# A change to a kernel

A Trainium2 kernel in raw Bass. Each change is traced through the code before it is run; then its result is given, and at the end why.

## The inputs

From the reference program:

~~~python
kernel_name = 'mk_perceiver_d1_seqx_r4_887c45'
~~~

The reference program's inputs, by name, type and shape:

~~~text
x: float32 [16, 64, 1024]
ctx_1024: float32 [16, 1601, 256]
mask_SxS2_ff0: float32 [64, 1601]
L0_attn_w_gate: float32 [2752, 1024]
L0_attn_w_up: float32 [2752, 1024]
L0_attn_w_down: float32 [1024, 2752]
L0_ffn_router_w: float32 [8, 1024]
L0_ffn_router_b: float32 [8]
L0_ffn_A: float32 [8, 16, 1024]
L0_ffn_Bm: float32 [8, 1024, 16]
~~~

## The kernel

This version passes the check below. Parts that the changes do not touch are left out, as marked.

~~~python
from contextlib import ExitStack
import numpy as np
import concourse.bass as bass
import concourse.mybir as mybir
F32 = mybir.dt.float32
F32R = mybir.dt.float32r
BF16 = mybir.dt.bfloat16
I32 = mybir.dt.int32
ALU = mybir.AluOpType
ACT = mybir.ActivationFunctionType
AX = mybir.AxisListType
B, S, D = 16, 64, 1024
T, HD = 1601, 32
NH, NG = 32, 8
I = 2752
# ... lines 16 to 18 left out
P = 128
TILES = TOK // P
DK = D // P
# ... lines 22 to 26 left out
TC = (T + P - 1) // P
# ... lines 28 to 30 left out
NJ = 344
NCH = I // NJ
IC = (I + P - 1) // P
ILAST = I - (IC - 1) * P
GROUP = 4
def identity(pool, tile, done, base=0):
# ... lines 37 to 50 left out
    def sem(name):
        sems.append(nc.alloc_semaphore(f"{phase}_{name}"))
        return sems[-1]
# ... lines 54 to 56 left out
        sem = places(nc, ctx, name)[2]
# ... lines 58 to 78 left out
        for to, of in halves or [(out, x)]:
# ... lines 80 to 84 left out
def query_stacks(nc, x, qstack):
    with ExitStack() as ctx:
        sb, ps, sem = places(nc, ctx, "queries")
# ... lines 88 to 92 left out
        BLK = NH // 4
        bank = [ps(f"qT{i}", [P, 512]) for i in range(BLK)]
# ... lines 95 to 174 left out
def attention(nc, x, ctx_nat, ctx_t, mask, qstack, shifts, x1):
    with ExitStack() as ctx:
        sb, ps, sem = places(nc, ctx, "attn")
# ... lines 178 to 226 left out
        exp_done = sem("exp_done")
        pv_done = sem("pv_done")
# ... lines 229 to 354 left out
        def _(dve):
# ... lines 356 to 384 left out
            def normalise(n, b, u, p):
# ... lines 386 to 394 left out
                for h in range(2):
                    half = slice(h * S, (h + 1) * S)
# ... lines 397 to 454 left out
        def _(pe):
# ... lines 456 to 489 left out
            def weigh(n, u, k):
                p, c = k // TC, k % TC
                pe.wait_ge(exp_done, n * STEPS + k + 2)
# ... lines 493 to 500 left out
                last.then_inc(pv_done, 1)
# ... lines 502 to 536 left out
def fast(nc, x, ctx_nat, ctx_t, mask, x1, w_gate, w_up_t, w_down, s, sk, u_t, router_wt, router_b, a_t, b_t, all_bad, out):
    with ExitStack() as ctx:
        sb, ps, sem = places(nc, ctx, "fast")
# ... lines 540 to 542 left out
        PAIR_BUFS = 2
        HALF = 2 * 512
        PER = TC
        ASTEPS = B * PER
# ... lines 547 to 562 left out
        outside = sb("outside", [P, 1], F32)
# ... lines 564 to 568 left out
        bank = [psum[:, i, :] for i in range(8)]
        ln1 = LayerNorm(nc, ctx, "fast_ln1")
        ln2 = LayerNorm(nc, ctx, "fast_ln2")
        ROUNDS = 7
# ... lines 573 to 585 stand in the diff
        iota = sb("iota", [P, 8], F32)
        total = sb("total", [P, TILES], F32)
        cut = sb("cut", [P, ROUNDS, TILES], F32)
        off = sb("off", [P, ROUNDS, TILES], F32)
# ... lines 590 to 600 left out
        ZW, UW, TW = DK * TOK, DK * P, 3 * P
        KW, VW = 2 * T + 6, TC * NG * HD
        Z_HI, Z_LO = 0, ZW
        KEYS = [Z_LO, Z_LO + KW + VW + TILES * D]
        XRES = Z_LO + KW + VW
        WIDE = Z_LO + ZW
        THIN = WIDE + 5 * I
# ... lines 608 to 611 left out
        PAIR = OD + 512
        WEIGHTS = PAIR + PAIR_BUFS * 4 * 256
# ... lines 614 to 622 left out
        def at(name, start, shape, dt=F32):
            return nc.alloc_sbuf_tensor_at("fast_" + name, [P] + shape, dt, offset=base + 4 * start)
# ... lines 625 to 633 left out
        probs = at("probs", PROBS, [RING, 2 * HALF])
        mask_s = probs[0:S, 0:1, :].rearrange("s r n -> s (r n)")[:, 0:T]
# ... lines 636 to 642 stand in the diff
        u_hi = [at(f"u_hi{j}", WEIGHTS + NW + UW * (2 + j), [DK, P], F32R) for j in range(2)]
        u_lo = [at(f"u_lo{j}", WEIGHTS + (NW + UW * 4) * (1 - j), [DK, P], F32R) for j in range(2)]
        u_out = [at(f"u_out{j}", OUT + 512 * j, [512]) for j in range(OUTS)]
        d_raw = [at(f"d_raw{j}", WEIGHTS + 3 * NW - 384 + D * j, [D]) for j in range(2)] + [at("d_raw2", WEIGHTS + NW + 2 * UW, [D])]
        d_hi = [at(f"d_hi{j}", WEIGHTS + 3 * NW - 384 + D * (2 + j), [D], F32R) for j in range(2)] + [
            at("d_hi2", WEIGHTS + NW, [D], F32R)]
        d_lo = [at("d_lo0", WEIGHTS + 3 * NW - 384 + D * 4, [D], F32R), at("d_lo1", WEIGHTS + UW, [D], F32R),
                at("d_lo2", WEIGHTS + NW + UW, [D], F32R)]
        xin = [at(f"xin{t}", Z_LO + D * t, [D]) for t in range(TILES)]
        z3 = [at(f"z3_{j}", Z_HI + D * j, [D]) for j in range(ZS)]
# ... lines 653 to 659 stand in the diff
        sx = at("sx", WIDE + 4 * I, [I])[:, :]
        t_sk = [at(f"t_sk{j}", THIN + 3 * BW * j, [3, BW]) for j in range(2)] + [
            at("t_sk2", Z_HI + D * (ZS + 3) + DK * (E + ER), [3, BW])]
# ... lines 663 to 681 left out
        settled = sb("settled", [P, TILES], F32)
        good = sb("good", [P, 1], F32)
        bad = sb("bad", [P, 1], F32)
        ln3 = LayerNorm(nc, ctx, "ffn_ln3")
        iota_ready = sem("iota_ready")
        z_ready = sem("z_ready")
# ... lines 688 to 694 stand in the diff
        g_copied = sem("g_copied")
        s_stored = [sem(f"s_stored{j}") for j in range(2)]
# ... lines 697 to 702 left out
        mag_full = [sem(f"mag_full{j}") for j in range(MAGS)]
# ... lines 704 to 706 left out
        step = sem("step")
# ... lines 708 to 737 left out
        bad_ready = sem("bad_ready")
# ... lines 739 to 741 left out
        before = lambda gi: sum(len(g) for g in GROUPS[:gi])
        steps = [0]
# ... lines 744 to 757 left out
        exp_done = sem("exp_done")
        paired = sem("paired")
        pv_done = sem("pv_done")
# ... lines 761 to 775 left out
        key_rows = lambda p: TLAST if p == LAST else P
        def pairs_before(g):
# ... lines 778 to 794 stand in the diff
        ZT_AT = {49: 0, 51: 1, 53: 2, 55: 3, 57: 4, 59: 5}
        ROUTE_AT = {48: 0, 50: 1, 52: 2, 54: 3, 56: 4, 58: 5}
# ... lines 797 to 800 left out
        TURN_HW_AT = {60: 0, 62: 1, 64: 2}
# ... lines 802 to 808 stand in the diff
            return {3: 6, 4: 7, 5: 2, 6: 6, 7: 7}.get(t, 4)
        def out_banks(t):
            return {3: (4, 5), 4: (0, 1), 5: (2, 3), 6: (4, 5), 7: (0, 1)}.get(t, (4, 5))
        def z_banks(t):
            return {6: (0, 1), 7: (2, 3)}.get(t, (4, 5))
# ... lines 814 to 816 left out
        def load_v(sp, b):
            v = ctx_nat[b:b + 1]
            sp.dma_start(vraw[b % BUFS][:, 0:TC - 1, :],
# ... lines 820 to 834 stand in the diff
                sp.dma_start(u_raw[f % 2][:, :, 0:rows(f)], w_up_t[:, :, f * P:f * P + rows(f)]
# ... lines 836 to 842 left out
            def load_mag(t):
                if t >= MAGS:
                    sp.wait_ge(kept, t - MAGS + 1)
                sp.dma_start(mag[t % MAGS], s[t * P:(t + 1) * P, :]).then_inc(mag_full[t % MAGS], 16)
            def load_sx(t):
                if t >= 1:
                    sp.wait_ge(sk_stored, 16 * t)
                sp.dma_start(sx, s[t * P:(t + 1) * P, :]).then_inc(sx_full, 16)
            def store_sk(t):
                sp.wait_ge(kept, t + 1)
                sp.dma_start(sk[t * P:(t + 1) * P, :], sx).then_inc(sk_stored, 16)
# ... lines 854 to 869 left out
            for t in range(TILES):
                sp.dma_start(xres[:, t, :], x[t * P:(t + 1) * P, :]).then_inc(x_full[t], 16)
                if t == 1:
                    load_k(sp, 0)
# ... lines 874 to 884 stand in the diff
                    sp.wait_ge(pv_done, (b + 1) * PER)
                    load_v(sp, b + BUFS)
                if b >= 4 and b % 2 == 0:
# ... lines 888 to 914 stand in the diff
                store_up(f)
            sp.wait_ge(u_done, 2 * IC)
            load_down(2)
            for n in range(STEPS):
                if n + DS < STEPS:
# ... lines 920 to 931 stand in the diff
                    sp.dma_start(aw[:, :, E:E + ER], a_t).then_inc(mix_full, 16)
# ... lines 933 to 937 left out
        def _(pool):
# ... lines 939 to 951 left out
            def add_residual(t):
                pool.wait_ge(o_normed, t + 1)
                pool.tensor_tensor(xres[:, t, :], xo[:, t % 2, :], xres[:, t, :], ALU.add).then_inc(x_added, 1)
            def add_pair(g):
# ... lines 956 to 958 left out
                pool.wait_ge(exp_done, 2 * g + 2)
                if n >= PAIR_BUFS:
                    pool.wait_ge(den_done, n + 1 - PAIR_BUFS)
                both = probs[:, g % RING, :].rearrange("p (h c q) -> p h c q", h=4, c=2)
# ... lines 963 to 974 stand in the diff
                add_pair(g)
                if g % PER == LAST and g // PER < 3:
                    split_first(g // PER)
                if g >= SCALE_AT and (g - SCALE_AT) % (2 * PER) == 0:
                    scale_output((g - SCALE_AT) // (2 * PER))
                if g >= RESIDUAL_AT and (g - RESIDUAL_AT) % (2 * PER) == 0:
                    add_residual((g - RESIDUAL_AT) // (2 * PER))
# ... lines 982 to 996 stand in the diff
                if f >= 2:
# ... lines 998 to 1000 left out
                pool.tensor_tensor(u_lo[j][:, :, 0:r], u_raw[j][:, :, 0:r], u_hi[j][:, :, 0:r].bitcast(F32),
                                   ALU.subtract).then_inc(u_lo_done, 1)
            for n in range(STEPS):
# ... lines 1004 to 1011 left out
                pool.tensor_tensor(d_lo[j][0:r, :], d_raw[j][0:r, :], d_hi[j][0:r, :].bitcast(F32),
                                   ALU.subtract).then_inc(d_lo_done, 1)
        @block.vector
        def _(dve):
            def prepare_mask():
                dve.wait_ge(mask_full, 16)
                dve.tensor_reduce(row_most[:, :], mask_s, AX.X, ALU.max).then_inc(mask_step, 1)
                dve.wait_ge(mask_step, 1)
                dve.tensor_scalar(mask_s, mask_s, row_most[:, 0:1], None, ALU.subtract).then_inc(mask_step, 1)
# ... lines 1021 to 1046 left out
            def add_mask(g, hp):
# ... lines 1048 to 1051 left out
                if h >= SLOTS:
                    dve.wait_ge(exp_done, h + 1 - SLOTS)
# ... lines 1054 to 1062 left out
                dve.tensor_tensor(into, of, m, ALU.add).then_inc(mask_added, 1)
# ... lines 1064 to 1071 left out
            def done(last):
                last.then_inc(step, 1)
                steps[0] += 1
# ... lines 1075 to 1079 left out
            def take_z_low(t, h):
                dve.wait_ge(z_hi_done, 2 * t + h + 1)
                ks, ts = slice(4 * h, 4 * h + 4), slice(t * P, (t + 1) * P)
# ... lines 1083 to 1099 left out
            dve.tensor_reduce(outside[:, :], inside[:, :], AX.X, ALU.min).then_inc(checked, 1)
            dve.wait_ge(checked, 3)
            dve.wait_ge(mask_step, 4)
            dve.tensor_tensor(outside[0:S, :], outside[0:S, :], row_inside[:, :], ALU.mult).then_inc(checked, 1)
            dve.wait_ge(checked, 4)
            dve.tensor_scalar(outside[:, :], outside[:, :], -1.0, 1.0, ALU.mult, ALU.add).then_inc(checked, 1)
            dve.wait_ge(checked, 5)
            def guess(p):
                dve.wait_ge(mag_ready, 2 * p + 2)
                if p >= 1:
                    dve.wait_ge(kept, 2 * p)
                dve.tensor_scalar(cut[:, 0, 2 * p:2 * p + 2], total[:, 2 * p:2 * p + 2], START / I, None,
                                  ALU.mult).then_inc(cut_ready, 1)
            def search(p, r):
                a, b = 2 * p, 2 * p + 1
                both = slice(a, b + 1)
                dve.wait_ge(cut_ready, p * ROUNDS + r + 1)
                if r == ROUNDS - 1:
                    dve.wait_ge(summed, (p + 1) * (ROUNDS - 1))
                for t in (a,) if r < ROUNDS - 1 else (a, b):
                    done(dve.tensor_scalar(below[0], mag[t % MAGS], cut[:, r, t:t + 1], None, ALU.is_lt, ALU.add,
                                           accum_out=count[:, t:t + 1]))
                    dve.wait_ge(step, steps[0])
                if r == ROUNDS - 1:
                    done(dve.tensor_scalar(off[:, r, both], count[:, both], -AIM, None, ALU.add))
                    dve.wait_ge(step, steps[0])
                    return
                dve.tensor_scalar(off[:, r, a:a + 1], count[:, a:a + 1], -AIM, None, ALU.add)
                dve.wait_ge(summed, p * (ROUNDS - 1) + r + 1)
                done(dve.tensor_scalar(off[:, r, b:b + 1], count[:, b:b + 1], 0.5, I / 2 - AIM, ALU.mult, ALU.add))
                f = off[:, r, both]
                dve.wait_ge(step, steps[0])
                if r == 0:
                    done(dve.scalar_tensor_tensor(da[:, :], f, SLOPE / I, total[:, both], ALU.mult, ALU.mult))
                else:
                    dve.tensor_tensor(db[:, :], cut[:, r, both], cut[:, r - 1, both], ALU.subtract)
                    done(dve.tensor_tensor(da[:, :], f, off[:, r - 1, both], ALU.subtract))
                    dve.wait_ge(step, steps[0])
                    done(dve.scalar_tensor_tensor(da[:, :], da[:, :], 0.0, da[:, :], ALU.is_equal, ALU.add))
                    dve.wait_ge(step, steps[0])
                    done(dve.reciprocal(da[:, :], da[:, :]))
                    dve.wait_ge(step, steps[0])
                    done(dve.tensor_tensor(da[:, :], da[:, :], db[:, :], ALU.mult))
                    dve.wait_ge(step, steps[0])
                    done(dve.tensor_tensor(da[:, :], da[:, :], f, ALU.mult))
                done(dve.tensor_tensor(db[:, :], f, f, ALU.mult))
                dve.wait_ge(step, steps[0])
                done(dve.scalar_tensor_tensor(da[:, :], db[:, :], float(WINDOW ** 2), da[:, :], ALU.is_ge, ALU.mult))
                dve.wait_ge(step, steps[0])
                dve.tensor_tensor(cut[:, r + 1, both], cut[:, r, both], da[:, :],
                                  ALU.subtract).then_inc(cut_ready, 1)
            def nearest(t):
                v = cut[:, ROUNDS - 1, t:t + 1]
                if t >= 1:
                    dve.wait_ge(kept, t)
                done(dve.scalar_tensor_tensor(near, mag[t % MAGS], v, mag[t % MAGS], ALU.is_lt, ALU.mult))
                dve.tensor_scalar(rank[:, :], off[:, ROUNDS - 1, t:t + 1], WINDOW - 1.0, None, ALU.add)
            def best(t):
                dve.wait_ge(step, steps[0])
                done(dve.max(top[:, :], near))
            def choose(t):
                dve.wait_ge(step, steps[0])
                done(dve.tensor_scalar(hit[:, :], iota[:, :], rank[:, :], None, ALU.is_equal))
                dve.tensor_scalar(at_most[:, :], iota[:, :], rank[:, :], None, ALU.is_ge)
                dve.wait_ge(step, steps[0])
                dve.tensor_reduce(found[:, :], hit[:, :], AX.X, ALU.add)
                done(dve.tensor_tensor(goes[:, :], hit[:, :], top[:, :], ALU.mult))
                dve.wait_ge(step, steps[0])
                done(dve.tensor_reduce(thr[:, :], goes[:, :], AX.X, ALU.add))
                dve.wait_ge(step, steps[0])
                dve.tensor_scalar(ends[:, :], top[:, 7:8], thr[:, :], None, ALU.not_equal)
                done(dve.scalar_tensor_tensor(hit[:, :], top[:, :], thr[:, :], at_most[:, :], ALU.is_equal, ALU.mult))
                dve.wait_ge(step, steps[0])
                dve.tensor_tensor(settled[:, t:t + 1], found[:, :], ends[:, :], ALU.mult)
                done(dve.tensor_scalar(goes[:, :], hit[:, :], -1.0, 2.0, ALU.add, ALU.mult))
                dve.wait_ge(step, steps[0])
                done(dve.scalar_tensor_tensor(goes[:, :], hit[:, :], thr[:, :], goes[:, :], ALU.mult, ALU.add))
                dve.wait_ge(step, steps[0])
                done(dve.match_replace(near, goes[:, :], mag[t % MAGS], -1.0))
            def keep(t):
                dve.wait_ge(step, steps[0])
# ... lines 1181 to 1187 stand in the diff
                for t in (2 * p, 2 * p + 1):
                    nearest(t)
# ... lines 1190 to 1199 stand in the diff
                dve.wait_ge(t_turned, n + 1)
                dve.wait_ge(tu_full[n % TURNS], 16 * (n // TURNS + 1))
# ... lines 1202 to 1204 left out
                dve.tensor_tensor(t_h[n % 2][0:r, 0:w], bank[6 + n % 2][0:r, 0:w], t_u[n % TURNS][0:r, 0:w],
                                  ALU.mult).then_inc(h_ready, 1)
            def take_low(n):
# ... lines 1208 to 1212 left out
                dve.tensor_tensor(h_lo[n % HS][0:r, 0:w], t_h[n % 2][0:r, 0:w], h_hi[n % HS][0:r, 0:w].bitcast(F32),
                                  ALU.subtract).then_inc(h_lo_done, 1)
            def add_in(gi):
                dve.wait_ge(xin_full, 16 * before(gi + 1))
                dve.wait_ge(d_done, IC * (gi + 1))
                for i, t in enumerate(GROUPS[gi]):
                    for o in range(2):
                        dve.tensor_tensor(xin[t][:, o * 512:(o + 1) * 512], bank[2 * i + o][:, :],
                                          xin[t][:, o * 512:(o + 1) * 512], ALU.add).then_inc(added, 1)
# ... lines 1222 to 1226 left out
            def take_h3(t):
# ... lines 1228 to 1230 left out
                dve.tensor_copy(h3[:, t, :], bank[h_bank(t)][:, E:E + ER]).then_inc(h3_copied, 1)
            def pick(p, r):
                ts = slice(*BATCHES[p])
                spread = lambda a: a.unsqueeze(2).broadcast_to([P, ts.stop - ts.start, E])
                if r == 0:
                    dve.wait_ge(early_ready, 1)
                    dve.wait_ge(h3_copied, ts.stop)
                else:
                    done(dve.scalar_tensor_tensor(left[:, 1, ts], first[:, 0, ts], -FMAX, left[:, 0, ts],
                                                  ALU.mult, ALU.add))
                    dve.wait_ge(step, steps[0])
                done(dve.tensor_reduce(best2[:, r, ts], left[:, r, ts], AX.X, ALU.max))
                dve.wait_ge(step, steps[0])
                done(dve.tensor_tensor(is_top[:, ts, :], left[:, r, ts], spread(best2[:, r, ts]), ALU.is_equal))
                dve.wait_ge(step, steps[0])
                done(dve.tensor_tensor(is_top[:, ts, :], is_top[:, ts, :], early[:, ts, :], ALU.mult))
                dve.wait_ge(step, steps[0])
                done(dve.tensor_reduce(key[:, ts], is_top[:, ts, :], AX.X, ALU.max))
                dve.wait_ge(step, steps[0])
                done(dve.tensor_tensor(first[:, r, ts], is_top[:, ts, :], spread(key[:, ts]), ALU.is_equal))
                dve.wait_ge(step, steps[0])
                if r == 1:
                    dve.tensor_tensor(diff[:, ts], best2[:, 1, ts], best2[:, 0, ts], ALU.subtract).then_inc(gate_ready, 1)
            def weights3(p):
                ts = slice(*BATCHES[p])
# ... lines 1256 to 1258 left out
                dve.wait_ge(step, steps[0])
                done(dve.reciprocal(share[:, 0, ts], both[:, ts]))
                dve.wait_ge(step, steps[0])
                done(dve.tensor_tensor(share[:, 1, ts], share[:, 1, ts], share[:, 0, ts], ALU.mult))
                dve.wait_ge(step, steps[0])
                for r in range(2):
                    done(dve.tensor_tensor(first[:, r, ts], first[:, r, ts], spread(share[:, r, ts]), ALU.mult))
                dve.wait_ge(step, steps[0])
                done(dve.tensor_tensor(wts[:, ts, :], first[:, 0, ts], first[:, 1, ts], ALU.add))
                dve.wait_ge(step, steps[0])
# ... lines 1269 to 1281 left out
            for n in range(STEPS):
                gi, k = divmod(n, IC)
                multiply(n)
                if n >= 1:
# ... lines 1286 to 1312 stand in the diff
                    take_h3(H3_AT[n])
                if n in PICK_AT:
# ... lines 1315 to 1343 left out
            dve.tensor_copy(all_bad, bank[6][0:HD, 0:1]).then_inc(bad_copied, 1)
# ... lines 1345 to 1347 left out
        def _(act):
# ... lines 1349 to 1358 left out
            def exponential(g, hp):
# ... lines 1360 to 1363 left out
                if g >= RING and hp == 0:
                    act.wait_ge(pv_done, g + 1 - RING)
                    act.wait_ge(paired, pairs_before(g + 1 - RING))
                act.activation(probs[0:r, g % RING, hp * HALF:(hp + 1) * HALF], masked[0:r, h % SLOTS, :],
                               ACT.Exp).then_inc(exp_done, 1)
            def copy_output(n):
# ... lines 1370 to 1372 left out
                act.copy(od_sb[:, :], o_acc[:, n % 2, :]).then_inc(o_copied, 1)
# ... lines 1374 to 1388 left out
            for g in range(ASTEPS):
                exponential(g, 0)
                exponential(g, 1)
                for u, at in ((0, COPY0_AT), (1, COPY1_AT)):
                    if g >= at and (g - at) % PER == 0:
                        copy_output(2 * ((g - at) // PER) + u)
                for u, at in ((0, SPREAD0_AT), (1, SPREAD1_AT)):
                    if g >= at and (g - at) % PER == 0:
                        spread_output(2 * ((g - at) // PER) + u)
            def take_z_high(t, h):
# ... lines 1399 to 1422 stand in the diff
                               ).then_inc(mag_ready, 1)
            def compare(p, r):
                t = 2 * p + 1
# ... lines 1426 to 1431 stand in the diff
                    act.wait_ge(sk_stored, 16 * (GROUPS[gi][-1] + 1))
                if q >= BLOCKS:
                    act.wait_ge(t_turned, 2 * (q - BLOCKS) + 2)
                m, t0, w = len(GROUPS[gi]), GROUPS[gi][0], min(BW, I - b * BW)
# ... lines 1436 to 1448 left out
            for i in range(2 * IC):
                f = i // 2
                act.wait_ge(u_done, i + 1)
# ... lines 1452 to 1462 stand in the diff
                    for n in range(TURNS):
                        load_u(n)
            def take_high(n):
                gi, k = divmod(n, IC)
# ... lines 1467 to 1470 left out
                act.copy(h_hi[n % HS][0:r, 0:w], t_h[n % 2][0:r, 0:w]).then_inc(h_hi_done, 1)
# ... lines 1472 to 1478 left out
            def share_out(p):
                ts = slice(*BATCHES[p])
                act.wait_ge(gate_ready, p + 1)
                act.activation(share[:, 1, ts], diff[:, ts], ACT.Exp).then_inc(exp_ready, 1)
            def take_hwt(t):
# ... lines 1484 to 1486 left out
                act.copy(hwt[:, t % 2, :], bank[hw_bank(t)][:, 0:P]).then_inc(hwt_ready, 1)
            load_block(2)
            for n in range(STEPS):
                take_high(n)
                if n + TURNS < STEPS:
# ... lines 1492 to 1502 stand in the diff
                    take_zt(ZT_AT[n])
                if n in SHARE_AT:
# ... lines 1505 to 1519 left out
        def _(pe):
# ... lines 1521 to 1559 left out
            def weigh(g):
                b, p = divmod(g, PER)
                r = key_rows(p)
                pe.wait_ge(exp_done, 2 * g + 2)
# ... lines 1564 to 1580 left out
                last.then_inc(pv_done, 1)
            def sum_up(g):
# ... lines 1583 to 1588 left out
                pe.wait_ge(paired, n + 1)
# ... lines 1590 to 1608 left out
            def turn_z(t):
                pe.wait_ge(z_ready, t + 1)
                if t == 0:
                    pe.wait_ge(mask_added, 2 * ASTEPS)
                for h in range(2):
                    if t >= 1:
                        pe.wait_ge(z_lo_done, 2 * t + h - 1)
                    for k in range(4):
# ... lines 1617 to 1650 stand in the diff
                    pe.wait_ge(u_copied, i - 3)
                gs = slice(g * 512, (g + 1) * 512)
                for k in range(DK):
                    for a, (wp, zp) in enumerate(((u_hi, z_hi), (u_hi, z_lo), (u_lo, z_hi))):
                        last = pe.matmul(bank[i % 4][0:r, :], wp[f % 2][:, k, 0:r], zp[:, k, gs],
# ... lines 1656 to 1669 left out
            def down(n):
# ... lines 1671 to 1676 left out
                for i in range(len(GROUPS[gi])):
                    if gi >= 1 and k == 0:
                        pe.wait_ge(added, 2 * (before(gi - 1) + min(i + 1, len(GROUPS[gi - 1]))))
                    ts = slice(i * P, (i + 1) * P)
# ... lines 1681 to 1710 left out
            def turn_hw(t):
# ... lines 1712 to 1724 left out
                pe.transpose(bank[hw_bank(t)][:, 0:P], hw[:, t % 2, :], eye[:, :]).then_inc(hw_turned, 1)
# ... lines 1726 to 1774 left out
def transposed_split(nc, x1, z_hi, z_lo):
    with ExitStack() as ctx:
        sb, ps, sem = places(nc, ctx, "z")
# ... lines 1778 to 1780 left out
        bank = [ps(f"zT{i}", [P, 4, P]) for i in range(4)]
# ... lines 1782 to 1784 left out
        z_ready = sem("z_ready")
# ... lines 1786 to 1797 left out
        def _(dve):
# ... lines 1799 to 1804 left out
            for t in range(TILES):
                if t + 1 < TILES:
                    normalise(t + 1)
                for h in range(2):
                    dve.wait_ge(hi_done, 2 * t + h + 1)
                    ks, ts = slice(4 * h, 4 * h + 4), slice(t * P, (t + 1) * P)
# ... lines 1811 to 1834 left out
class Search:
    ROUNDS = 32
    STEPS = 7
    def __init__(self, nc, ctx, name, thr, need):
        sb, _, sem = places(nc, ctx, name)
# ... lines 1840 to 1857 left out
        self.settled = sem("settled")
# ... lines 1859 to 1933 left out
def project(nc, name, w, z_hi, z_lo, out, search=None):
    with ExitStack() as ctx:
        sb, ps, sem = places(nc, ctx, name)
        BANKS = TILES
        raw = sb("raw", [P, DK, NJ], F32)
        hi = sb("hi", [P, 2, DK, NJ], F32R)
        lo = sb("lo", [P, 2, DK, NJ], F32R)
        res = sb("res", [P, TILES, NJ], F32)
        bank = [ps(f"bank{i}", [P, 512]) for i in range(BANKS)]
# ... lines 1943 to 2007 left out
        def _(pe):
            with pe.Fori(0, NCH // 2) as it:
                for j in range(2):
                    n = it * 2 + j
                    pe.wait_ge(lo_done, n + 1)
                    for t in range(TILES):
                        pe.wait_ge(copied, n * TILES + t + 2)
                        ts = slice(t * P, (t + 1) * P)
# ... lines 2016 to 2020 left out
def kept_rows(nc, group, s_in, u_in, thr, need, h_hi, h_lo):
    with ExitStack() as ctx:
        sb, ps, sem = places(nc, ctx, f"kept{group}")
# ... lines 2024 to 2029 left out
        QUADS = (IC + 3) // 4
        bank = [ps(f"hT{i}", [P, 4, P]) for i in range(QUADS)]
# ... lines 2032 to 2127 left out
def down(nc, group, w_down, h_hi, h_lo, x1, x2, search=None):
    with ExitStack() as ctx:
        sb, ps, sem = places(nc, ctx, f"down{group}")
        RAWS = 3
        raw = sb("raw", [P, RAWS, D], F32)
# ... lines 2133 to 2199 left out
        def _(pe):
            for k in range(IC):
                pe.wait_ge(lo_done, k + 1)
                for t in range(GROUP):
                    ts = slice(t * P, (t + 1) * P)
# ... lines 2205 to 2210 left out
def mixture(nc, name, x2, router_wt, router_b, a_t, b_t, out):
    with ExitStack() as ctx:
        sb, ps, sem = places(nc, ctx, name)
# ... lines 2214 to 2229 left out
        gate = sb("gate", [P, 2, TILES], F32)
# ... lines 2231 to 2244 left out
        z_ready = sem("z3_ready")
# ... lines 2246 to 2249 left out
        step = sem("gate_step")
# ... lines 2251 to 2386 left out
def anew(nc, x, ctx_nat, ctx_t, mask, w_gate, w_up, w_down, router_wt, router_b, a_t, b_t, out,
# ... lines 2388 to 2390 left out
    with nc.sbuf_tensor("thr", [P, GROUP], I32) as thr, nc.sbuf_tensor("need", [P, GROUP], F32) as need:
        search = (s, thr[:, :], need[:, :])
# ... lines 2393 to 2404 left out
def program(nc, x, ctx_nat, ctx_t, mask, w_gate, w_up, w_up_t, w_down, router_wt, router_b, a_t, b_t, out):
# ... lines 2406 to 2413 left out
    with nc.sbuf_tensor("all_bad", [HD, 1], I32) as all_bad:
        fast(nc, x, ctx_nat, ctx_t, mask, x1, w_gate, w_up_t, w_down, s, sk, u_t, router_wt, router_b, a_t, b_t, all_bad[:, :], out)
        bad = nc.values_load(all_bad[0:1, 0:1], min_val=0, max_val=4 * P)
# ... lines 2417 to 2449 left out
~~~

## The check

Each version is built for the chip and then run in the instruction-level simulator with its race detector on. The run must end, and the outputs must be finite and agree with the reference within bounds. A version can fail by a data race, a semaphore race, a deadlock, NaN or inf, wrong values, a read of memory that it has not written, or a refusal by the build. The simulator fills memory that was never written with NaN and refuses most reads of bytes that still belong to an earlier tile.

## Change 1, to the kernel above

~~~diff
--- before.py
+++ after.py
@@ -573,13 +573,15 @@
         START, SLOPE, WINDOW = 0.755, 5.3e-4, 4
         AIM = float(KEEP_OUT + WINDOW - 1)
         PAIRS = TILES // 2
+        HT = TILES // 2
+        CHUNKS = 2 * NCH
+        SLOTS_G = CHUNKS * HT
         GROUPS = ((0, 1, 2), (3, 4, 5), (6, 7))
         STEPS = len(GROUPS) * IC
         MAGS, TURNS, BLOCKS, HS, DS, OUTS, ZS = 3, 4, 3, 3, 3, 4, 3
         BW = 2 * P
         GB = IC // 2
         ER = E * R
-        LAST_AT = 2 * IC
         GATE_BANKS = (0, 1, 2, 3, 6, 7)
         GBANKS = len(GATE_BANKS)
         NW = DK * NJ
@@ -636,7 +638,7 @@
         zin = [xres[:, t, :] for t in range(TILES - 1)] + [xo[:, 0, :]]
         z_hi = at("z_hi", Z_HI, [DK, TOK], F32R)
         z_lo = at("z_lo", Z_LO, [DK, TOK], F32R)
-        g_raw = at("g_raw", WEIGHTS, [DK, NJ])
+        g_raw = [at("g_raw0", WEIGHTS, [DK, NJ]), at("g_raw1", THIN + 2 * HT * NJ, [DK, NJ])]
         g_hi = [at(f"g_hi{j}", WEIGHTS + NW * (1 + 2 * j), [DK, NJ], F32R) for j in range(2)]
         g_lo = [at(f"g_lo{j}", WEIGHTS + NW * (2 + 2 * j), [DK, NJ], F32R) for j in range(2)]
         u_raw = [at(f"u_raw{j}", WEIGHTS + NW + UW * j, [DK, P]) for j in range(2)]
@@ -653,7 +655,7 @@
         zt = [at(f"zt{j}", Z_HI + D * (ZS + j), [DK, P]) for j in range(2)]
         aw = at("aw", Z_HI + D * (ZS + 2), [DK, E + ER])
         bw = at("bw", Z_HI + D * (ZS + 2) + DK * (E + ER), [D])
-        res = [at(f"res{j}", WIDE + 3 * I + TILES * NJ * j, [TILES, NJ]) for j in range(2)]
+        res = [at(f"res{j}", THIN + HT * NJ * j, [HT, NJ]) for j in range(2)]
         mag = [at(f"mag{j}", WIDE + I * j, [I])[:, :] for j in range(MAGS)]
         near = at("near", WIDE + 3 * I, [I])[:, :]
         below = [at(f"below{j}", WIDE + 3 * I + I // 2 * j, [I], BF16)[:, :] for j in range(2)]
@@ -688,7 +690,7 @@
         z_turned = sem("z_turned")
         z_hi_done = sem("z_hi_done")
         z_lo_done = sem("z_lo_done")
-        g_full = sem("g_full")
+        g_full = [sem(f"g_full{j}") for j in range(2)]
         g_hi_done = sem("g_hi_done")
         g_lo_done = sem("g_lo_done")
         g_done = sem("g_done")
@@ -778,17 +780,16 @@
             b, p = divmod(g, PER)
             return b * (PER - 1) + p - (1 if p > LAST else 0)
         block = ctx.enter_context(nc.Block())
-        U_PAIRS = 2
-        ABS_AT = (0, 1, 13, 14, 27, 28, 38)
-        ROUNDS_AT = (2, 16, 30)
-        MAG_AT = {0: (0, 1, 2), 6: (3,), 8: (4,), 13: (5,), 14: (6,)}
-        SK_AT = {6: 0, 8: 1, 13: 2, 14: 3}
-        LATE_SK_AT = {5: 4, 9: 5, 28: 6, 32: 7}
-        LATE_SX_AT = {7: 5, 11: 6, 30: 7}
-        LATE_MAG_AT, LATE_ABS_AT, LATE_ROUNDS_AT = 6, 8, 9
+        GATE_ABS_AT = {36: 0, 37: 1, 44: 2, 54: 3}
+        GATE_ROUNDS_AT = (38, 55)
+        UP_ABS_AT = {4: 4, 5: 5, 12: 6, 19: 7}
+        UP_ROUNDS_AT = (6, 20)
+        GATE_SK_AT = {12: 0, 13: 1}
+        GATE_MAG_AT = {12: 3}
+        UP_SK_AT = {1: 2, 3: 3, 9: 4, 10: 5, 15: 6, 17: 7}
+        UP_MAG_AT = {0: 4, 1: 5, 3: 6, 9: 7}
         LOAD_X_AT = {0: 0, 12: 1, 30: 2}
         MIX_W_AT = 24
-        FINISH_AT = {0: 4, 4: 5, 24: 6, 28: 7}
         BATCHES = ((0, 3), (3, 6), (6, 8))
         LN3_AT = {36: 0, 38: 1, 40: 2, 49: 3, 51: 4, 53: 5}
         TURN3_AT = {47: 0, 49: 1, 51: 2, 53: 3, 55: 4, 57: 5}
@@ -802,7 +803,6 @@
         HWT_AT = {62: 0, 64: 1}
         MIX_AT = {61: 0, 63: 1, 65: 2}
         ADD_AT = {62: 0, 64: 1}
-        BAD_AT = 42
         def h_bank(t):
             return {6: 6, 7: 7}.get(t, 4)
         def hw_bank(t):
@@ -820,15 +820,27 @@
                          v[:, 0:(TC - 1) * P].rearrange("o (c p) d -> p (o c) d", p=P)).then_inc(v_full[b % BUFS], 16)
             sp.dma_start(vraw[b % BUFS][0:TLAST, TC - 1, :],
                          v[:, (TC - 1) * P:T].rearrange("o p d -> (o p) d")).then_inc(v_full[b % BUFS], 16)
+        def raw(c):
+            return (c + 1) % 2 if c >= 1 else 0
+        def raw_loads(c):
+            if c == 0:
+                return 1
+            return c // 2 if c % 2 == 0 else (c + 1) // 2 + 1
         @block.sync
         def _(sp):
-            def load_gate(n):
-                sp.wait_ge(g_lo_done, n)
-                sp.dma_start(g_raw[:, :, :], w_gate[n]).then_inc(g_full, 16)
-            def store_gate(n):
-                sp.wait_ge(g_copied, (n + 1) * TILES)
-                sp.dma_start(s[:, n * NJ:(n + 1) * NJ].rearrange("(t p) c -> p t c", p=P), res[n % 2][:, :, :]
-                             ).then_inc(s_stored[n % 2], 16)
+            def load_gate(c):
+                if c == 1:
+                    sp.wait_ge(g_lo_done, 1)
+                if c == 2:
+                    sp.wait_ge(exp_done, 2 * ASTEPS)
+                if c >= 3:
+                    sp.wait_ge(g_lo_done, c - 1)
+                sp.dma_start(g_raw[raw(c)][:, :, :], w_gate[c % NCH]).then_inc(g_full[raw(c)], 16)
+            def store_gate(c):
+                half, n = divmod(c, NCH)
+                sp.wait_ge(g_copied, (c + 1) * HT)
+                sp.dma_start(s[half * HT * P:(half + 1) * HT * P, n * NJ:(n + 1) * NJ].rearrange("(t p) c -> p t c", p=P),
+                             res[c % 2][:, :, :]).then_inc(s_stored[c % 2], 16)
             def load_up(f):
                 if f >= 2:
                     sp.wait_ge(u_lo_done, f - 1)
@@ -874,11 +886,10 @@
                     load_v(sp, 0)
             load_k(sp, 1)
             load_v(sp, 1)
-            sp.dma_start(g_raw[:, :, :], w_gate[0]).then_inc(g_full, 16)
+            load_gate(0)
             for b in range(B):
                 if b == 3:
-                    sp.wait_ge(g_lo_done, 1)
-                    sp.dma_start(g_raw[:, :, :], w_gate[1]).then_inc(g_full, 16)
+                    load_gate(1)
                 if b + BUFS < B:
                     sp.wait_ge(scores_ready, 2 * (b + 1) * PER)
                     load_k(sp, b + BUFS)
@@ -888,27 +899,37 @@
                     store_x1(b // 2 - 2)
             for t in range(TILES - 2, TILES):
                 store_x1(t)
-            for n in range(NCH):
-                if 1 <= n < NCH - 1:
-                    load_gate(n + 1)
-                if n + 1 == NCH:
-                    sp.wait_ge(g_done, (NCH - 1) * TILES)
+            for c in range(CHUNKS):
+                if c + 2 < CHUNKS:
+                    load_gate(c + 2)
+                if c + 1 == CHUNKS:
+                    sp.wait_ge(g_done, (CHUNKS - 1) * HT)
                     load_up(0)
                     load_up(1)
-                store_gate(n)
+                store_gate(c)
+                if c + 1 == NCH:
+                    for j in range(2):
+                        sp.wait_ge(s_stored[j], 16 * (NCH // 2))
+                    for t in range(MAGS):
+                        load_mag(t)
+                    load_sx(0)
+                if c in GATE_SK_AT:
+                    store_sk(GATE_SK_AT[c])
+                    load_sx(GATE_SK_AT[c] + 1)
+                if c in GATE_MAG_AT:
+                    load_mag(GATE_MAG_AT[c])
             for f in range(IC):
                 if f + 2 < IC:
                     load_up(f + 2)
                 if f == 0:
                     for j in range(2):
-                        sp.wait_ge(s_stored[j], 16 * (NCH // 2))
-                if f in SK_AT:
-                    store_sk(SK_AT[f])
-                    load_sx(SK_AT[f] + 1)
-                for t in MAG_AT.get(f, ()):
-                    load_mag(t)
-                if f == 0:
-                    load_sx(0)
+                        sp.wait_ge(s_stored[j], 16 * NCH)
+                if f in UP_SK_AT:
+                    store_sk(UP_SK_AT[f])
+                    if UP_SK_AT[f] + 1 < TILES:
+                        load_sx(UP_SK_AT[f] + 1)
+                if f in UP_MAG_AT:
+                    load_mag(UP_MAG_AT[f])
                 if f == IC - 1:
                     for n in range(2):
                         load_down(n)
@@ -920,12 +941,6 @@
                     load_down(n + DS)
                 if n in LOAD_X_AT:
                     load_x(LOAD_X_AT[n])
-                if n in LATE_SK_AT:
-                    store_sk(LATE_SK_AT[n])
-                if n in LATE_SX_AT:
-                    load_sx(LATE_SX_AT[n])
-                if n == LATE_MAG_AT:
-                    load_mag(TILES - 1)
                 if n == MIX_W_AT:
                     sp.dma_start(bias[:, :], router_b.broadcast_to([P, E])).then_inc(mix_full, 16)
                     sp.dma_start(aw[:, :, 0:E], router_wt).then_inc(mix_full, 16)
@@ -963,12 +978,12 @@
                 pool.tensor_tensor(pair[:, n % PAIR_BUFS], both[:, :, 0, :], both[:, :, 1, :], ALU.add).then_inc(paired, 1)
             def split_first(part):
                 if part == 0:
-                    pool.wait_ge(g_full, 16)
-                    pool.tensor_copy(g_hi[0][:, :, :], g_raw[:, :, :]).then_inc(g_hi_done, 1)
+                    pool.wait_ge(g_full[0], 16)
+                    pool.tensor_copy(g_hi[0][:, :, :], g_raw[0][:, :, :]).then_inc(g_hi_done, 1)
                     return
                 ks = slice(0, DK // 2) if part == 1 else slice(DK // 2, DK)
                 pool.wait_ge(g_hi_done, 1)
-                last = pool.tensor_tensor(g_lo[0][:, ks, :], g_raw[:, ks, :], g_hi[0][:, ks, :].bitcast(F32), ALU.subtract)
+                last = pool.tensor_tensor(g_lo[0][:, ks, :], g_raw[0][:, ks, :], g_hi[0][:, ks, :].bitcast(F32), ALU.subtract)
                 if part == 2:
                     last.then_inc(g_lo_done, 1)
             for g in range(ASTEPS):
@@ -982,15 +997,14 @@
             add_residual(TILES - 2)
             scale_output(TILES - 1)
             add_residual(TILES - 1)
-            pool.wait_ge(pv_done, ASTEPS)
-            for n in range(1, NCH):
-                j = n % 2
-                pool.wait_ge(g_full, 16 * (n + 1))
-                if n >= 2:
-                    pool.wait_ge(g_done, (n - 1) * TILES)
-                pool.tensor_copy(g_hi[j][:, :, :], g_raw[:, :, :]).then_inc(g_hi_done, 1)
-                pool.wait_ge(g_hi_done, n + 1)
-                pool.tensor_tensor(g_lo[j][:, :, :], g_raw[:, :, :], g_hi[j][:, :, :].bitcast(F32), ALU.subtract).then_inc(g_lo_done, 1)
+            for c in range(1, CHUNKS):
+                j = c % 2
+                if c == 1:
+                    pool.wait_ge(z_ready, TILES)
+                    pool.wait_ge(pv_done, ASTEPS)
+                pool.wait_ge(g_hi_done, c + 1)
+                pool.tensor_tensor(g_lo[j][:, :, :], g_raw[raw(c)][:, :, :], g_hi[j][:, :, :].bitcast(F32),
+                                   ALU.subtract).then_inc(g_lo_done, 1)
             for f in range(IC):
                 j, r = f % 2, rows(f)
                 pool.wait_ge(u_full[j], 16 * (f // 2 + 1))
@@ -1181,7 +1195,7 @@
                 dve.wait_ge(sx_full, 16 * (t + 1))
                 dve.scalar_tensor_tensor(sx, near, thr[:, :], sx, ALU.is_ge, ALU.mult).then_inc(kept, 1)
             dve.wait_ge(iota_ready, 1)
-            for p in range(U_PAIRS):
+            for p in range(PAIRS):
                 guess(p)
                 for r in range(ROUNDS):
                     search(p, r)
@@ -1190,10 +1204,12 @@
                     best(t)
                     choose(t)
                     keep(t)
-            for r in range(ROUNDS):
-                if r == 0:
-                    guess(U_PAIRS)
-                search(U_PAIRS, r)
+                dve.wait_ge(step, steps[0])
+                done(dve.tensor_reduce(good[:, :], settled[:, :], AX.X, ALU.min))
+                dve.wait_ge(step, steps[0])
+                done(dve.tensor_scalar(bad[:, :], good[:, :], -1.0, 1.0, ALU.mult, ALU.add))
+                dve.wait_ge(step, steps[0])
+                dve.tensor_tensor(bad[:, :], bad[:, :], outside[:, :], ALU.add).then_inc(bad_ready, 1)
             def multiply(n):
                 gi, k = divmod(n, IC)
                 w, r = len(GROUPS[gi]) * P, rows(k)
@@ -1286,27 +1302,6 @@
                     take_low(n - 1)
                 if gi >= 1 and k == 2:
                     add_in(gi - 1)
-                for at_step, t in FINISH_AT.items():
-                    if n == at_step:
-                        nearest(t)
-                    if n == at_step + 1:
-                        best(t)
-                    if n == at_step + 2:
-                        choose(t)
-                    if n == at_step + 3:
-                        keep(t)
-                if n == LATE_ROUNDS_AT:
-                    guess(PAIRS - 1)
-                r, off_beat = divmod(n - LATE_ROUNDS_AT, 2)
-                if 0 <= r < ROUNDS and off_beat == 0:
-                    search(PAIRS - 1, r)
-                if n == BAD_AT:
-                    dve.wait_ge(step, steps[0])
-                    done(dve.tensor_reduce(good[:, :], settled[:, :], AX.X, ALU.min))
-                    dve.wait_ge(step, steps[0])
-                    done(dve.tensor_scalar(bad[:, :], good[:, :], -1.0, 1.0, ALU.mult, ALU.add))
-                    dve.wait_ge(step, steps[0])
-                    dve.tensor_tensor(bad[:, :], bad[:, :], outside[:, :], ALU.add).then_inc(bad_ready, 1)
                 if n in LN3_AT:
                     normalise3(LN3_AT[n])
                 if n in H3_AT:
@@ -1399,24 +1394,37 @@
                 act.wait_ge(z_turned, 2 * t + h + 1)
                 act.copy(z_hi[:, 4 * h:4 * h + 4, t * P:(t + 1) * P],
                          bank[4 + h].rearrange("p (k t) -> p k t", t=P)).then_inc(z_hi_done, 1)
+            def take_gate(q):
+                c, t = divmod(q, HT)
+                if t == 0 and c >= 2:
+                    act.wait_ge(s_stored[c % 2], 16 * (c // 2))
+                act.wait_ge(g_done, q + 1)
+                act.activation(res[c % 2][:, t, :], bank[GATE_BANKS[q % GBANKS]][:, 0:NJ], ACT.Silu).then_inc(g_copied, 1)
+            def take_weights(c):
+                act.wait_ge(g_full[raw(c)], 16 * raw_loads(c))
+                if c == 1:
+                    act.wait_ge(pv_done, ASTEPS)
+                    act.wait_ge(paired, B * (PER - 1))
+                else:
+                    act.wait_ge(g_done, (c - 1) * HT)
+                act.copy(g_hi[c % 2][:, :, :], g_raw[raw(c)][:, :, :]).then_inc(g_hi_done, 1)
             ln2.scalar(act, 0)
             copy_output(UNITS - 1)
             take_z_high(0, 0)
             ln2.scalar(act, 1)
             take_z_high(0, 1)
             spread_output(UNITS - 1)
-            for t in range(1, TILES):
+            for t in range(1, TILES - 1):
                 if t + 1 < TILES:
                     ln2.scalar(act, t + 1)
                 for h in range(2):
                     take_z_high(t, h)
-            for n in range(NCH):
-                for t in range(TILES):
-                    i = n * TILES + t
-                    if t == 0 and n >= 2:
-                        act.wait_ge(s_stored[n % 2], 16 * (n // 2))
-                    act.wait_ge(g_done, i + 1)
-                    act.activation(res[n % 2][:, t, :], bank[GATE_BANKS[i % GBANKS]][:, 0:NJ], ACT.Silu).then_inc(g_copied, 1)
+                if t == 3:
+                    take_weights(1)
+            for q in range(HT):
+                take_gate(q)
+            for h in range(2):
+                take_z_high(TILES - 1, h)
             def measure(t):
                 act.wait_ge(mag_full[t % MAGS], 16 * (t // MAGS + 1))
                 act.activation(mag[t % MAGS], mag[t % MAGS], ACT.Abs, accum_out=total[:, t:t + 1]
@@ -1426,6 +1434,15 @@
                 act.wait_ge(cut_ready, p * ROUNDS + r + 1)
                 act.activation(below[1], mag[t % MAGS], ACT.Sign, bias=cut[:, r, t:t + 1], scale=-1.0,
                                accum_out=count[:, t:t + 1]).then_inc(summed, 1)
+            for q in range(HT, SLOTS_G):
+                take_gate(q)
+                if q % HT == 0 and q // HT + 1 < CHUNKS:
+                    take_weights(q // HT + 1)
+                if q in GATE_ABS_AT:
+                    measure(GATE_ABS_AT[q])
+                for p in range(2):
+                    if 0 <= q - GATE_ROUNDS_AT[p] < ROUNDS - 1:
+                        compare(p, q - GATE_ROUNDS_AT[p])
             def load_block(q):
                 gi, b = divmod(q, GB)
                 if b == 0:
@@ -1452,11 +1469,11 @@
                 if i >= OUTS:
                     act.wait_ge(u_stored[i % OUTS], 16 * (i // OUTS))
                 act.copy(u_out[i % OUTS][0:rows(f), :], bank[i % 4][0:rows(f), :]).then_inc(u_copied, 1)
-                if i in ABS_AT:
-                    measure(ABS_AT.index(i))
-                for p in range(U_PAIRS + 1):
-                    if 0 <= i - ROUNDS_AT[p] < ROUNDS - 1:
-                        compare(p, i - ROUNDS_AT[p])
+                if i in UP_ABS_AT:
+                    measure(UP_ABS_AT[i])
+                for p in range(2):
+                    if 0 <= i - UP_ROUNDS_AT[p] < ROUNDS - 1:
+                        compare(p + 2, i - UP_ROUNDS_AT[p])
                 if i == 2 * IC - 4:
                     for q in range(2):
                         load_block(q)
@@ -1492,11 +1509,6 @@
                     load_u(n + TURNS)
                 if n % 2 == 1 and n // 2 + BLOCKS < STEPS // 2:
                     load_block(n // 2 + BLOCKS)
-                if n == LATE_ABS_AT:
-                    measure(TILES - 1)
-                r, off_beat = divmod(n - LATE_ROUNDS_AT, 2)
-                if 0 <= r < ROUNDS - 1 and off_beat == 0:
-                    compare(PAIRS - 1, r)
                 if n in LN3_AT:
                     ln3.scalar(act, LN3_AT[n])
                 if n in ZT_AT:
@@ -1617,34 +1629,34 @@
                         last = pe.transpose(bank[4 + h][:, k * P:(k + 1) * P],
                                             zin[t][:, (4 * h + k) * P:(4 * h + k + 1) * P], eye[:, :])
                     last.then_inc(z_turned, 1)
-            def gate(n, t):
-                i = n * TILES + t
-                if t == 0:
-                    pe.wait_ge(g_lo_done, n + 1)
-                if n == 0:
+            def gate(q):
+                c, i = divmod(q, HT)
+                t = c // NCH * HT + i
+                if i == 0:
+                    pe.wait_ge(g_lo_done, c + 1)
+                if c % NCH == 0:
                     pe.wait_ge(z_lo_done, 2 * t + 2)
-                if i >= GBANKS:
-                    pe.wait_ge(g_copied, i - GBANKS + 1)
-                elif GATE_BANKS[i] >= 6:
+                if q >= GBANKS:
+                    pe.wait_ge(g_copied, q - GBANKS + 1)
+                elif GATE_BANKS[q] >= 6:
                     pe.wait_ge(o_spread, UNITS)
                 ts = slice(t * P, (t + 1) * P)
                 for k in range(DK):
                     for a, (zp, wp) in enumerate(((z_hi, g_hi), (z_hi, g_lo), (z_lo, g_hi))):
-                        last = pe.matmul(bank[GATE_BANKS[i % GBANKS]][:, 0:NJ], zp[:, k, ts], wp[n % 2][:, k, :],
+                        last = pe.matmul(bank[GATE_BANKS[q % GBANKS]][:, 0:NJ], zp[:, k, ts], wp[c % 2][:, k, :],
                                          start=(k == 0 and a == 0), stop=(k == DK - 1 and a == 2))
                 last.then_inc(g_done, 1)
             turn_z(0)
             turn_output(UNITS - 1)
-            for n in range(NCH):
-                for t in range(TILES):
-                    if n == 0 and t + 1 < TILES:
-                        turn_z(t + 1)
-                    gate(n, t)
+            for q in range(SLOTS_G):
+                if q + 1 < TILES:
+                    turn_z(q + 1)
+                gate(q)
             def up(i):
                 f, g = divmod(i, 2)
                 r = rows(f)
                 if i == 0:
-                    pe.wait_ge(g_copied, NCH * TILES)
+                    pe.wait_ge(g_copied, SLOTS_G)
                 if g == 0:
                     pe.wait_ge(u_lo_done, f + 1)
                 if i >= 4:
~~~

### Trace

1. Diff, hunk by hunk.
 - Constants: HT=4, CHUNKS=16, SLOTS_G=64; LAST_AT goes.
 - `g_raw` becomes two buffers; `res` becomes [4, 344] twice at THIN; `g_full` becomes two semaphores.
 - The `*_AT` tables are rewritten.
 - `raw`, `raw_loads`, `load_gate`, `store_gate` work by half-tile chunks.
 - The sync loops for gate and up move the mag, sx and sk transfers.
 - Pool `split_first` and the lo-split loop; the hi copy goes to the Scalar queue.
 - Vector: `for p in range(PAIRS)` now holds the whole search, and the `settled`/`good`/`bad` block moves there; the FINISH_AT, LATE and BAD_AT code leaves the down loop.
 - Scalar: `take_gate`, `take_weights`, `measure` and `compare` placement.
 - Tensor: `gate(q)` and the wait in `up`.

2. Sizes. NCH = 2752/344 = 8, NW = 2752 words. `res` covers THIN to THIN+2752, and `g_raw1` covers THIN+2752 to THIN+5504. WIDE = 8192+8192 = 16384 and THIN = 30144. mag lies at 16384..24640, near and below at 24640..27392, sx at 27392..30144. None meets the new `res` or `g_raw1`, so the search can overlap the gate phase. The attention buffers above THIN are in lines left out.

3. Do raw slots and load counts agree? raw: c=0→0, 1→0, 2→1, 3→0, 4→1. Loads into slot 0 are c=0 and every odd c (1, 3, 5 and so on); `raw_loads(1)`=2, `raw_loads(3)`=3. Slot 1: `raw_loads(2)`=1, `raw_loads(4)`=2. `load_gate(3)` waits `g_lo_done` 2, so chunk 1 is fully split. `load_gate(15)` waits 14, chunk 13 done. Counts agree.

4. Can `g_hi_done` be met by the wrong engine? Pool makes increment 1. Scalar makes increment 2 after `g_full[0]` reaches 32, and that load waited `g_lo_done` 1, which Pool gives after its own wait on `g_hi_done` 1. Ordered. For c>=2 the Scalar copy waits `g_done` (c-1)*4: chunk c-2 has been read by the matmuls, which had waited on its `g_lo_done`. Pool's write of `g_lo[j]` follows through `g_hi_done` c+1.

5. Does the start deadlock? Tensor runs `turn_z(q+1)` then `gate(q)`. gate(4) needs `g_lo_done` 2, hence Pool's `z_ready` 8 and Scalar's `take_weights(1)`, placed at t=3. `ln2.scalar(7)` is issued at t=6 before `take_z_high(6)`, so `z_ready` 8 does not wait on turn_z(6) in the printed order. gate(6) needs `g_copied` 1; Scalar reaches `take_gate(0)` after tile 6, whose turn precedes gate(5). gate(0..3) use tiles 0..3 only, so delaying tile 7's high half blocks nothing. gate(32) waits `z_lo_done` 10, met.

6. Gate stores. c=2 waits `s_stored[0]` 16; c=15 waits `s_stored[1]` 112. At c=7 sync waits 64 on each, so all columns of tiles 0..3 are in `s` before `load_mag(0..2)`. After c=15 the wait is 128 each before tiles 4..7 are read.

7. Does the search deadlock with the gate loop? measure(0), (1) at q=36, 37; compare(0,0..5) at q=38..43. Sync at c=12 waits kept 1, which needs only those, then loads sx 1 and mag 3. measure(3) at q=54 waits `mag_full[0]` 32, issued at c=12. compare(1,0) at q=55 needs kept 2, whose sx load is also at c=12. take_weights(15) at q=56 needs the load at sync c=13, issued before that iteration's kept wait. No cycle.

8. Up phase. measure(4) at i=4 uses the mag load at f=0. measure(5) at i=5 uses f=1, which needs kept 3; compares of pair 1 ended at q=60. compare(2,0) at i=6 needs kept 4, with sx 3 loaded at f=1. measure(6) at i=12 uses f=3, reachable after `u_copied` 6. measure(7) at i=19 uses f=9, reachable after `u_copied` 18. compare(3,0) at i=20 needs kept 6, sx 5 loaded at f=9. kept 7 and 8 feed f=15 and f=17. This closes.

9. below[1] aliases the second half of near. compare(p,0) waits the cut from `guess(p)`, which waits kept 2p, so earlier reads of near are over. nearest follows the `summed` wait of the last round. Ordered.

10. The moved bad block. Its lines `dve.wait_ge(step, steps[0])`, `tensor_reduce(good[:, :], settled[:, :], AX.X, ALU.min)` stand at 16 columns, the indentation of `guess(p)` and `for t in (2 * p, 2 * p + 1):`, while `for p in range(PAIRS):` stands at 12. They therefore run once per pair, four times. `settled` is [P, 8]. What has written it at p=0? `choose(t)` writes `settled[:, t:t + 1]` for t=0 and 1 only. The reduce reads all eight columns, so columns 2..7 have no printed writer. At p=1 columns 4..7 are missing, at p=2 columns 6 and 7. Before the change the reduce ran at step 42, after all eight `choose` calls, so no initial fill was needed and none is printed.

11. Does the last pass mask this? At p=3 all columns are written, and good and bad are overwritten with proper values. `bad_ready` now gets four increments from one in-order queue, the consumers being in lines left out. The final value is sound, but the read at p=0 has already happened. The memory was never written under this name, and the simulator's fill there is NaN.

12. Forecast. The chunk pipeline and semaphore counts close. The certain fault on every schedule is the read of `settled` columns 2..7 at p=0, a read of unwritten memory, met before any output. An unseen fill of `settled` would be the only escape.

Verdict before the run: it reads memory that it has not written, or goes out of bounds (chance of passing: 21 in 100).

### Result

The version read memory that it had not written, or went out of bounds.

~~~text
RuntimeError: Attempt to read data for sbuf tensor fast_settled (id: 131) accessed memory that's partially uninitialized
~~~

## Trying a fix

Step 10 found it: `fast_settled` is `settled`, [P, 8], and partially uninitialized because the p=0 reduce spans all eight columns after only two writes. The repair must place the whole bad block behind all four pairs, which also restores one `bad_ready` increment.

~~~diff
--- before.py
+++ after.py
@@ -1205,10 +1205,10 @@
                     choose(t)
                     keep(t)
-                dve.wait_ge(step, steps[0])
-                done(dve.tensor_reduce(good[:, :], settled[:, :], AX.X, ALU.min))
-                dve.wait_ge(step, steps[0])
-                done(dve.tensor_scalar(bad[:, :], good[:, :], -1.0, 1.0, ALU.mult, ALU.add))
-                dve.wait_ge(step, steps[0])
-                dve.tensor_tensor(bad[:, :], bad[:, :], outside[:, :], ALU.add).then_inc(bad_ready, 1)
+            dve.wait_ge(step, steps[0])
+            done(dve.tensor_reduce(good[:, :], settled[:, :], AX.X, ALU.min))
+            dve.wait_ge(step, steps[0])
+            done(dve.tensor_scalar(bad[:, :], good[:, :], -1.0, 1.0, ALU.mult, ALU.add))
+            dve.wait_ge(step, steps[0])
+            dve.tensor_tensor(bad[:, :], bad[:, :], outside[:, :], ALU.add).then_inc(bad_ready, 1)
             def multiply(n):
                 gi, k = divmod(n, IC)
~~~

The reduce now follows `choose(7)`, whose later `done` calls make the wait on `step` cover every `settled` column. `bad_ready` rises once, as before the change. No space or engine order changes. The remaining risk is a fault that the early stop hid: attention buffers in left-out lines under the new `res` and `g_raw1`, or a race in the chunk pipeline. The printed counts for loads, stores and the search close, so a pass is more likely. Chance of passing: 77 in 100.

The patched version passed the check.

The run confirms the cure: the full reduce now reads complete columns, and the check passes, though the patched version was not run on a chip. The early search and the chunk pipeline stay, so nothing is given up. "The repair must place" is too strong: a fill of `settled` would also end the refusal. "No space or engine order changes" is false: the Vector queue runs the block once, after pair 3.

## Why change 1 failed

The deciding rule, that a read of unwritten bytes such as this `tensor_reduce`'s is refused, comes from the check and the message. Before the change `BAD_AT = 42` protected the reduce, since the last `keep` stood at step 31. Chip effect, not run: the fourth pass rewrites `good` and `bad` from complete data, so a late consumer sees right values; whether one could read a premature `bad` after the first increment depends on lines left out, so harm is unclear.

The trace in hindsight. The forecast was right, and step 10 decided it. The message settles the doubt in step 12 about "An unseen fill of `settled`": none covered the whole buffer. Step 8's "reachable after `u_copied` 6" and "`u_copied` 18" rest on the body of `store_up`, which is left out. Step 11's "The final value is sound" holds for the last write of `bad`, but leaves open whether a consumer could read earlier, since the wait on `bad_ready` is also left out; the patched version has one increment in place of four. The NaN fill in step 11 was not seen, because the read was refused first.

To carry over. When a whole-buffer reduction moves next to a loop that fills the buffer a few columns per trip, read its indentation and list which columns are written at its first execution. Count also how often its semaphore increment now fires.
